# Item attention recommender scoring with neighbour embeddings and a sigmoid cosine score

A Trainium2 kernel in Tile, and a series of changes to it. Each change is traced through the code, then its result is given.

The first block walks all items in batches of two subtiles, gathers 32 neighbours each on the Pool queue, forms two small softmax attentions with VectorE and ScalarE, and stores the finished rows in the DRAM tensors `table` and `ttab`. The second block takes 128 user columns in five steps of 20 history rows: gathers into a three-deep ring `rows`, a product and a 32×32 block transpose on VectorE into `xbs`, sixteen SP DMAs into `xT`, then five matmuls of 512 columns through `w1T`, a Relu, and a second matmul that accumulates the scores of a user in one PSUM bank. Under `manual_schedule` the listed engines keep the order of the code. Waits between them come from tracked accesses, thinned by `covered` and replaced by one manual wait of `copy` on the last matmul of the step two before. A last block reduces all users to one scalar and writes the sigmoid of a cosine.

## The inputs

The reference program's inputs, by name, type and shape:

~~~text
r_history: int32 [16384, 100]
r_target: int32 [16384]
L0_rec_near_pois: int32 [50000, 32]
L0_rec_E_in: float32 [50001, 32]
L0_rec_E_out: float32 [50001, 32]
L0_rec_E_hist: float32 [50001, 64]
L0_rec_E_tgt: float32 [50001, 64]
L0_rec_W1: float32 [128, 128]
L0_rec_b1: float32 [128]
L0_rec_W2: float32 [1, 128]
~~~

## The kernel

This version passes the check below.

~~~python
import math
from contextlib import ExitStack
import concourse.bass as bass
import concourse.tile as tile
from concourse import mybir
from concourse.bass import ds
from concourse.masks import make_identity
from concourse._compat import with_exitstack
F32 = mybir.dt.float32
I32 = mybir.dt.int32
U8 = mybir.dt.uint8
E = mybir.EngineType
AF = mybir.ActivationFunctionType
ALU = mybir.AluOpType
AX = mybir.AxisListType
P = 128
ITEMS = 50001
K = 32
G = 32
DE = 64
D = 128
HID = 128
B = 16384
L = 100
EPS = 1e-8
NSUB = 17
NITER = -(-ITEMS // (P * NSUB))
ROWS = NITER * P * NSUB
UC = B // P
BSUB = 4
LQ = 20
NCH = L // LQ
Q = 4
GS = 32
COLS = 512
NG = L * P // COLS
PER = NG // NCH
W = 1 + D
M = 2
HB = 3
XB = 2
ZB = 4
LS = 4
@with_exitstack
def kernel_body(
    ctx: ExitStack,
    tc: tile.TileContext,
    history: bass.AP,
    target: bass.AP,
    near: bass.AP,
    egeo: bass.AP,
    ehist: bass.AP,
    etgt: bass.AP,
    w1: bass.AP,
    b1: bass.AP,
    w2: bass.AP,
    out: bass.AP,
):
    nc = tc.nc
    const = ctx.enter_context(tc.tile_pool(name="const", bufs=1))
    dram = ctx.enter_context(tc.tile_pool(name="dram", bufs=1, space=bass.MemoryType.DRAM))
    table = dram.tile([ROWS, W], F32, name="table")
    ttab = dram.tile([ROWS, D], F32, name="ttab")
    ident = const.tile([P, P], F32, name="ident")
    make_identity(nc, ident)
    ones = const.tile([P, P], F32, name="ones")
    nc.vector.memset(ones, 1.0)
    b1_sb = const.tile([HID, 1], F32, name="b1_sb")
    w2_sb = const.tile([HID, 1], F32, name="w2_sb")
    w1_sb = const.tile([HID, D], F32, name="w1_sb")
    w1T = const.tile([D, HID], F32, name="w1T")
    pick = const.tile([HID, NG, GS], F32, name="pick")
    scale = 1.0 / math.sqrt(G)
    near_v = near.rearrange("(i p j) k -> i p j k", p=P, j=NSUB)
    egeo_v = egeo.rearrange("(i p j) d -> i p j d", p=P, j=NSUB)
    ehist_v = ehist.rearrange("(i p j) d -> i p j d", p=P, j=NSUB)
    table_v = table.rearrange("(i p j) d -> i p j d", p=P, j=NSUB)
    ttab_v = ttab.rearrange("(i p j) d -> i p j d", p=P, j=NSUB)
    num = const.tile([P, UC], F32, name="num")
    den = const.tile([P, UC], F32, name="den")
    tsum = const.tile([P, UC], F32, name="tsum")
    tsq = const.tile([P, UC], F32, name="tsq")
    tidx = const.tile([P, UC], I32, name="tidx")
    tidf = const.tile([P, UC], F32, name="tidf")
    root = const.tile([P, UC], F32, name="root")
    part = const.tile([P, UC], F32, name="part")
    n2 = const.tile([P, UC], F32, name="n2")
    pred = const.tile([P, UC], F32, name="pred")
    res = const.tile([P, UC], F32, name="res")
    psum1 = const.tile([P, 1], F32, name="psum1")
    total = const.tile([P, 1], F32, name="total")
    n1 = const.tile([P, 1], F32, name="n1")
    hist_v = history.rearrange("(p i j) l -> i p j l", p=P, j=BSUB)
    u_in = ctx.enter_context(tc.tile_pool(name="u_in", bufs=4))
    u_t = ctx.enter_context(tc.tile_pool(name="u_t", bufs=3))
    u_h = ctx.enter_context(tc.tile_pool(name="u_h", bufs=1))
    rows = [u_h.tile([P, LQ, W], F32, name=f"h{i}") for i in range(HB)]
    hists = {}
    def history_of(i):
        hists[i] = u_in.tile([P, BSUB, L], I32, name="hidx")
        nc.sync.dma_start(hists[i], hist_v[i])
    with (
        tc.manual_schedule(engines={E.Activation, E.DVE, E.SP}),
        tc.tile_pool(name="n_in", bufs=2) as n_in,
        tc.tile_pool(name="n_v", bufs=4) as n_v,
        tc.tile_pool(name="n_p", bufs=1) as n_p,
        tc.tile_pool(name="n_s", bufs=3) as n_s,
        tc.tile_pool(name="n_ps", bufs=2, space=bass.MemoryType.PSUM) as n_ps,
    ):
        its = {}
        subs = {}
        def load(it):
            nidx = n_in.tile([P, NSUB, K], I32, name="nidx")
            nc.sync.dma_start(nidx, near_v[it])
            own = n_in.tile([P, NSUB, 2 * G], F32, name="own")
            nc.sync.dma_start(own, egeo_v[it])
            row = n_in.tile([P, NSUB, W + G], F32, name="row")
            nc.sync.dma_start(row[:, :, 1 : 1 + DE], ehist_v[it])
            its[it] = (nidx, own, row)
        def gather(b):
            v = n_v.tile([P, M, K, 2, G], F32, name="v")
            subs[b]["v"] = v
            for m, s in enumerate(subs[b]["tiles"]):
                it, j = divmod(s, NSUB)
                if j == NSUB // 2 and it + 1 < NITER:
                    load(it + 1)
                nidx = its[it][0]
                for k in range(K):
                    nc.gpsimd.indirect_dma_start(
                        out=v[:, m, k].rearrange("p t d -> p (t d)"),
                        out_offset=None,
                        in_=egeo,
                        in_offset=bass.IndirectOffsetOnAxis(ap=nidx[:, j, k : k + 1], axis=0),
                    )
        def products(b):
            n = len(subs[b]["tiles"])
            v = subs[b]["v"][:, 0:n]
            own_ps = n_ps.tile([P, M, 1, 2 * G], F32, name="own_ps")
            for m, s in enumerate(subs[b]["tiles"]):
                it, j = divmod(s, NSUB)
                nc.scalar.copy(own_ps[:, m, 0, :], its[it][1][:, j, :])
            prod = n_p.tile([P, M, K, 2, G], F32, name="prod")
            nc.vector.tensor_tensor(
                prod[:, 0:n].rearrange("p m k t d -> p m k (t d)"),
                v.rearrange("p m k t d -> p m k (t d)"),
                own_ps[:, 0:n].to_broadcast([P, n, K, 2 * G]),
                ALU.mult,
            )
            sc = n_s.tile([P, M, 2, K], F32, name="sc")
            nc.vector.tensor_reduce(
                sc[:, 0:n].rearrange("p m t k -> p m k t"), prod[:, 0:n], AX.X, ALU.add
            )
            top = n_s.tile([P, M, 2], F32, name="top")
            nc.vector.tensor_reduce(top[:, 0:n], sc[:, 0:n], AX.X, ALU.max)
            nc.vector.tensor_scalar(top[:, 0:n], top[:, 0:n], -scale, None, ALU.mult)
            ex = n_ps.tile([P, M, 2, K], F32, name="ex")
            tot = n_s.tile([P, M, 2, 1], F32, name="tot")
            for m in range(n):
                for t in range(2):
                    nc.scalar.activation(
                        ex[:, m, t, :],
                        sc[:, m, t, :],
                        AF.Exp,
                        bias=top[:, m, t : t + 1],
                        scale=scale,
                        accum_out=tot[:, m, t, :],
                    )
            subs[b]["ex"] = (ex, tot)
        def attended(b):
            n = len(subs[b]["tiles"])
            ex, tot = subs[b]["ex"]
            wv = n_p.tile([P, M, 2, G, K], F32, name="wv")
            for m in range(n):
                for t in range(2):
                    nc.vector.tensor_tensor(
                        wv[:, m, t].rearrange("p d k -> p k d"),
                        subs[b]["v"][:, m, :, t, :],
                        ex[:, m, t, :].rearrange("p (k o) -> p k o", o=1).to_broadcast([P, K, G]),
                        ALU.mult,
                    )
            nc.vector.reciprocal(tot[:, 0:n], tot[:, 0:n])
            att = n_s.tile([P, M, 2, G], F32, name="att")
            nc.vector.tensor_reduce(att[:, 0:n], wv[:, 0:n], AX.X, ALU.add)
            for m, s in enumerate(subs[b]["tiles"]):
                it, j = divmod(s, NSUB)
                nc.vector.tensor_tensor(
                    its[it][2][:, j, 1 + DE : W].rearrange("p (t d) -> p t d", t=2),
                    att[:, m],
                    tot[:, m].to_broadcast([P, 2, G]),
                    ALU.mult,
                )
        def finish(b):
            for s in subs.pop(b)["tiles"]:
                it, j = divmod(s, NSUB)
                row = its[it][2]
                if j == NSUB - 1 or (it == NITER - 1 and j == NSUB - 2):
                    j0 = NSUB - 1 if it == NITER - 1 and j == NSUB - 1 else 0
                    js = slice(j0, j + 1)
                    nc.scalar.copy(row[:, js, W : W + G], row[:, js, 1 + DE : 1 + DE + G])
                    nc.vector.tensor_reduce(row[:, js, 0], row[:, js, 1:W], AX.X, ALU.add)
                    nc.sync.dma_start(
                        ttab_v[it][:, js, DE:D], row[:, js, 1 + DE + G : W + G]
                    )
                    nc.scalar.dma_start(table_v[it][:, js, :], row[:, js, 0:W])
                if j == NSUB - 1:
                    del its[it]
        NT = NITER * NSUB
        batches = [range(s, min(s + M, NT)) for s in range(0, NT, M)]
        load(0)
        nc.sync.dma_start(b1_sb, b1.rearrange("(h o) -> h o", o=1))
        nc.sync.dma_start(w2_sb, w2.rearrange("o h -> h o"))
        nc.sync.dma_start(w1_sb, w1)
        nc.sync.dma_start(tidx, target.rearrange("(p c) -> p c", p=P))
        history_of(0)
        history_of(1)
        for b in range(len(batches) + 2):
            if b < len(batches):
                subs[b] = {"tiles": batches[b]}
                gather(b)
            if b == 1:
                nc.scalar.dma_start(ttab[0 : ITEMS - 1, 0:DE], etgt[0 : ITEMS - 1, :])
                nc.scalar.dma_start(ttab[ITEMS - 1 : ITEMS, 0:DE], etgt[ITEMS - 1 : ITEMS, :])
                nc.vector.tensor_copy(tidf, tidx)
                nc.vector.memset(pick, 0.0)
                for g in range(NG):
                    nc.vector.tensor_copy(pick[:, g, g : g + 1], w2_sb)
                w1_ps = n_ps.tile([D, HID], F32, name="w1_ps")
                nc.tensor.transpose(w1_ps, w1_sb, ident)
                nc.vector.tensor_copy(w1T, w1_ps)
            if 0 <= b - 2 < len(batches):
                attended(b - 2)
                finish(b - 2)
            if 0 <= b - 1 < len(batches):
                products(b - 1)
    with (
        tc.manual_schedule(engines={E.PE, E.Activation, E.DVE, E.SP, E.Pool}),
        tc.tile_pool(name="u_x", bufs=2) as u_x,
        tc.tile_pool(name="u_b", bufs=1) as u_b,
        tc.tile_pool(name="u_m", bufs=3) as u_m,
        tc.tile_pool(name="u_z", bufs=1) as u_z,
        tc.tile_pool(name="u_s", bufs=3) as u_s,
        tc.tile_pool(name="ps_r", bufs=2, space=bass.MemoryType.PSUM) as ps_r,
        tc.tile_pool(name="ps_t", bufs=2, space=bass.MemoryType.PSUM) as ps_t,
        tc.tile_pool(name="ps_s", bufs=2, space=bass.MemoryType.PSUM) as ps_s,
    ):
        users = {}
        landed, went, turned, moved, hid, zs = {}, {}, {}, {}, {}, {}
        bank, first, second, third = {}, {}, {}, {}
        zr = [u_z.tile([HID, 2, COLS], F32, name=f"z{i}") for i in range(ZB)]
        xbs = [u_b.tile([P, Q, LQ, GS], F32, name=f"xb{i}") for i in range(XB)]
        SYNC = mybir.DependencyInfo(
            mybir.DependencyClass.Sync, mybir.DependencyReason.DATA
        )
        def after(one, other):
            tc.add_manual_dep(one.ins, other.ins.name, SYNC, reason="waited for once for all that follows")
        def covered(one, other):
            tc.declare_no_dep(one.ins, other.ins, reason="a later wait or one engine's order covers it")
        def target_rows(c):
            t = u_t.tile([P, D], F32, name="t")
            nc.gpsimd.indirect_dma_start(
                out=t,
                out_offset=None,
                in_=ttab[0:ITEMS, :],
                in_offset=bass.IndirectOffsetOnAxis(ap=tidx[:, c : c + 1], axis=0),
            )
            users[c] = {"t": t, "hidx": hists[c // BSUB][:, c % BSUB, :]}
        def target_work(c):
            u = users[c]
            t = u["t"]
            u["tp"] = ps_t.tile([P, 1, D], F32, name="tp")
            nc.scalar.copy(u["tp"][:, 0, :], t)
            nc.vector.tensor_reduce(tsum[:, c : c + 1], t, AX.X, ALU.add)
            junk = u_t.tile([P, D], F32, name="junk", bufs=1)
            nc.scalar.activation(junk, t, AF.Square, accum_out=tsq[:, c : c + 1])
            keep = u_s.tile([P, L], F32, name="keep")
            idf = u_s.tile([P, L], F32, name="idf", bufs=1)
            nc.vector.tensor_copy(idf, u["hidx"])
            nc.vector.tensor_scalar(keep, idf, 0.0, None, ALU.not_equal)
            nc.vector.scalar_tensor_tensor(
                keep, idf, tidf[:, c : c + 1], keep, ALU.not_equal, ALU.mult
            )
            u["keep"] = keep
            u["hsum"] = u_s.tile([P, L], F32, name="hsum")
        def gather(s):
            c, k = divmod(s, NCH)
            for q in range(LQ):
                l = k * LQ + q
                landed[s, q] = nc.gpsimd.indirect_dma_start(
                    out=rows[s % HB][:, q, :],
                    out_offset=None,
                    in_=table,
                    in_offset=bass.IndirectOffsetOnAxis(
                        ap=users[c]["hidx"][:, l : l + 1], axis=0
                    ),
                )
        def blocks(s):
            c, k = divmod(s, NCH)
            u = users[c]
            h = rows[s % HB]
            x = u_x.tile([P, LQ, D], F32, name="x")
            made = nc.vector.tensor_tensor(
                x,
                h[:, :, 1:W],
                u["tp"].to_broadcast([P, LQ, D]),
                ALU.mult,
            )
            copy = nc.vector.tensor_copy(
                u["hsum"][:, k * LQ : (k + 1) * LQ], h[:, :, 0:1].rearrange("p q o -> p (q o)")
            )
            for q in range(LQ - 1):
                gone = landed.pop((s, q))
                covered(made, gone)
                covered(copy, gone)
            xb = xbs[s % XB]
            turn = nc.vector.transpose(
                xb.rearrange("p b q j -> p q b j"), x.rearrange("p q (b i) -> p q b i", b=Q)
            )
            if s >= XB:
                after(copy, first.pop(s - XB))
                for r in range(s - XB, -1, -XB):
                    for other in went[r]:
                        covered(turn, other)
            turned[s] = xb
        def move(s):
            xb = turned.pop(s)
            xT = u_m.tile([D, Q, LQ * GS], F32, name="xT")
            went[s] = [
                nc.sync.dma_start(
                    xT[b * GS : (b + 1) * GS, a, :],
                    xb[a * GS : (a + 1) * GS, b].rearrange("p q j -> p (q j)"),
                )
                for b in range(Q)
                for a in range(Q)
            ]
            moved[s] = xT.rearrange("d a n -> d (a n)")
        def hidden(n):
            s, m = divmod(n, PER)
            if n % 2 == 0:
                hid[n // 2] = ps_r.tile([HID, 2, COLS], F32, name="z_ps")
            one = nc.tensor.matmul(
                hid[n // 2][:, n % 2, :],
                w1T,
                moved[s][:, m * COLS : (m + 1) * COLS],
                start=True,
                stop=True,
            )
            if m == PER - 1:
                first[s] = one
                moved.pop(s)
        def relu(pair):
            zs[pair] = zr[pair % ZB]
            second[pair] = nc.scalar.activation(zs[pair], hid.pop(pair), AF.Relu, bias=b1_sb)
            if pair >= ZB:
                covered(second[pair], second.pop(pair - ZB))
                covered(second[pair], third.pop(2 * (pair - ZB)))
                covered(second[pair], third.pop(2 * (pair - ZB) + 1))
        def scored(n):
            c, g = divmod(n, NG)
            if g == 0:
                bank[c] = ps_s.tile([GS, COLS], F32, name="bank")
            third[n] = nc.tensor.matmul(
                bank[c], pick[:, g, :], zs[n // 2][:, n % 2, :], start=g == 0, stop=g == NG - 1
            )
            if n % 2 == 1:
                zs.pop(n // 2)
        def weights(c):
            flat = u_t.tile([GS, COLS], F32, name="flat", bufs=2)
            nc.vector.transpose(
                flat.rearrange("p (g n) -> p n g", g=GS), bank.pop(c).rearrange("p (n j) -> p n j", j=GS)
            )
            score = u_s.tile([P, L], F32, name="score")
            of = flat[:, 0 : Q * L].rearrange("p (k a q) -> p k a q", k=NCH, a=Q)
            for a in range(Q):
                nc.sync.dma_start(
                    score[a * GS : (a + 1) * GS, :].rearrange("p (k q) -> p k q", k=NCH), of[:, :, a, :]
                )
            users[c]["score"] = score
        def ended(c):
            u = users.pop(c)
            ea = u_s.tile([P, L], F32, name="ea", bufs=2)
            nc.scalar.activation(ea, u["score"], AF.Exp)
            u["ea"] = ea
            return u
        def summed(c, u):
            ea = u["ea"]
            nc.vector.tensor_tensor(ea, ea, u["keep"], ALU.mult)
            nc.vector.tensor_reduce(den[:, c : c + 1], ea, AX.X, ALU.add)
            nc.vector.tensor_tensor(ea, ea, u["hsum"], ALU.mult)
            nc.vector.tensor_reduce(num[:, c : c + 1], ea, AX.X, ALU.add)
        USERS = UC
        last = USERS * NCH
        groups = USERS * NG
        target_rows(0)
        target_work(0)
        for s in range(last + 3):
            c, k = divmod(s, NCH)
            if s < last:
                if k == 0 and c % BSUB == 2 and 0 < c // BSUB and c // BSUB + 1 < UC // BSUB:
                    history_of(c // BSUB + 1)
                if k == 1 and c + 1 < USERS:
                    target_rows(c + 1)
                gather(s)
                blocks(s)
                move(s)
                if k == 3 and c + 1 < USERS:
                    target_work(c + 1)
            for m in range(PER):
                n = s * PER + m
                if n < groups:
                    hidden(n)
                    if n % 2 == 1:
                        relu(n // 2)
                if 0 <= n - LS < groups:
                    scored(n - LS)
            done, left = divmod(s - NCH, NCH)
            if 0 <= done < USERS and left == 1:
                weights(done)
            if 0 <= done < USERS and left == 2:
                summed(done, ended(done))
    with (
        tc.manual_schedule(engines={E.PE, E.Activation, E.DVE, E.SP, E.Pool}),
        tc.tile_pool(name="f_p", bufs=1, space=bass.MemoryType.PSUM) as f_p,
    ):
        nc.scalar.activation(root, den, AF.Sqrt)
        nc.vector.tensor_scalar(n2, tsq, EPS * EPS, None, ALU.max)
        nc.scalar.activation(n2, n2, AF.Sqrt)
        nc.vector.reciprocal(root, root)
        nc.vector.tensor_tensor(part, num, root, ALU.mult)
        nc.vector.tensor_reduce(psum1, part, AX.X, ALU.add)
        s_ps = f_p.tile([P, 1], F32, name="s_ps")
        nc.tensor.matmul(s_ps, ones, psum1, start=True, stop=True)
        nc.vector.tensor_copy(total, s_ps)
        nc.vector.tensor_tensor(n1, total, total, ALU.mult)
        nc.vector.tensor_scalar(n1, n1, float(D), EPS * EPS, ALU.mult, ALU.max)
        nc.scalar.activation(n1, n1, AF.Sqrt)
        nc.vector.tensor_scalar(pred, tsum, total, None, ALU.mult)
        nc.vector.tensor_scalar(n2, n2, n1, None, ALU.mult)
        nc.vector.reciprocal(n2, n2)
        nc.vector.tensor_tensor(pred, pred, n2, ALU.mult)
        nc.scalar.activation(res, pred, AF.Sigmoid)
        nc.sync.dma_start(out.rearrange("(p c) -> p c", p=P), res)
def kernel(
    r_history,
    r_target,
    L0_rec_near_pois,
    L0_rec_E_in,
    L0_rec_E_out,
    L0_rec_E_hist,
    L0_rec_E_tgt,
    L0_rec_W1,
    L0_rec_b1,
    L0_rec_W2,
):
    import numpy as _np
    import concourse.bacc as _bacc
    import concourse.tile as _tile
    from concourse import mybir as _mybir
    from concourse.bass_utils import run_bass_kernel_spmd as _run
    near = _np.asarray(L0_rec_near_pois)
    pad = _np.full((ROWS - near.shape[0], K), ITEMS - 1, dtype=near.dtype)
    egeo = _np.zeros((ROWS, 2 * G), dtype=_np.asarray(L0_rec_E_in).dtype)
    egeo[:ITEMS, :G] = L0_rec_E_in
    egeo[:ITEMS, G:] = L0_rec_E_out
    ehist = _np.zeros((ROWS, DE), dtype=_np.asarray(L0_rec_E_hist).dtype)
    ehist[:ITEMS] = L0_rec_E_hist
    given = {
        "history": r_history,
        "target": r_target,
        "near": _np.concatenate([near, pad], axis=0),
        "egeo": egeo,
        "ehist": ehist,
        "etgt": L0_rec_E_tgt,
        "w1": L0_rec_W1,
        "b1": L0_rec_b1,
        "w2": L0_rec_W2,
    }
    nc = _bacc.Bacc("TRN2", target_bir_lowering=False, num_devices=1)
    arrays, args = {}, []
    for name, a in given.items():
        a = _np.ascontiguousarray(a)
        arrays[f"in_{name}_dram"] = a
        args.append(
            nc.dram_tensor(
                f"in_{name}_dram", a.shape, _mybir.dt.from_np(a.dtype), kind="ExternalInput"
            ).ap()
        )
    args.append(nc.dram_tensor("out_0_dram", (B,), F32, kind="ExternalOutput").ap())
    with _tile.TileContext(nc) as tc:
        kernel_body(tc, *args)
    r = _run(nc, [arrays], core_ids=[0])
    return r.results[0]["out_0_dram"]
~~~

## The check

Each version is built for the chip and then run in the instruction-level simulator with its race detector on. The run must end, and the outputs must be finite and agree with the reference within bounds. A version can fail by a data race (a PSUM bank conflict among them), a semaphore race, a deadlock, NaN or inf, wrong values, a read of memory that it has not written, or a refusal by the build. The simulator fills memory that was never written with NaN and refuses most reads of bytes that still belong to an earlier tile. Tile gives a tile its slot at its first write; tiles of one tag take their slots in the order in which the code first writes them, while other ready work may be reordered; a deadlock over slots is found when the kernel is built.

## Change 1, to the kernel above

~~~diff
--- before.py
+++ after.py
@@ -239,8 +239,7 @@
         tc.tile_pool(name="u_m", bufs=3) as u_m,
         tc.tile_pool(name="u_z", bufs=1) as u_z,
         tc.tile_pool(name="u_s", bufs=3) as u_s,
-        tc.tile_pool(name="ps_r", bufs=2, space=bass.MemoryType.PSUM) as ps_r,
-        tc.tile_pool(name="ps_t", bufs=2, space=bass.MemoryType.PSUM) as ps_t,
+        tc.tile_pool(name="ps_r", bufs=3, space=bass.MemoryType.PSUM) as ps_r,
         tc.tile_pool(name="ps_s", bufs=2, space=bass.MemoryType.PSUM) as ps_s,
     ):
         users = {}
@@ -267,8 +266,6 @@
         def target_work(c):
             u = users[c]
             t = u["t"]
-            u["tp"] = ps_t.tile([P, 1, D], F32, name="tp")
-            nc.scalar.copy(u["tp"][:, 0, :], t)
             nc.vector.tensor_reduce(tsum[:, c : c + 1], t, AX.X, ALU.add)
             junk = u_t.tile([P, D], F32, name="junk", bufs=1)
             nc.scalar.activation(junk, t, AF.Square, accum_out=tsq[:, c : c + 1])
@@ -301,7 +298,7 @@
             made = nc.vector.tensor_tensor(
                 x,
                 h[:, :, 1:W],
-                u["tp"].to_broadcast([P, LQ, D]),
+                u["t"].rearrange("p (o d) -> p o d", o=1).to_broadcast([P, LQ, D]),
                 ALU.mult,
             )
             copy = nc.vector.tensor_copy(
~~~

The change drops the PSUM tile `tp` and its ScalarE copy, lets the product in `blocks` read the target row `t` from SBUF directly, and gives `ps_r` three slots. Two things are to be checked: whether `ps_r` and `ps_s` together fit the eight PSUM banks, and whether each `t` stays in its `u_t` slot, with its gather waited for, until the user's last `blocks` has read it.

A `z_ps` tile is `[HID, 2, COLS]` in F32, 4 KiB per partition or two 2 KiB banks, so three slots take six banks. A `bank` tile has 512 F32 columns, one bank, and `ps_s` holds two. With `ps_t` gone the sum is 6 + 2 = 8, the number of banks that the Trainium skill (PSUM — Partial Sum Buffer) gives per partition. `n_ps` closed with the first block.

The gather in `target_rows(c)` writes `t` in step 5c - 4, and `made` reads it in steps 5c to 5c + 4. `covered` is called with the gathers in `landed`, the DMAs in `went` and the entries of `second` and `third`, never with this gather, so every DVE read of `t` keeps its wait for the gather.

`u_t` has three slots for `t`. The gather for c reuses the slot of c - 3, whose last reader is `blocks` in step 5(c - 3) + 4 = 5c - 11, seven steps before the gather. The slot wait points back in the code and closes no circle. The rearranged `t` has the shape `[P, 1, D]` that `tp` had, so the product is the same.

Verdict: it passes the check.

Result: the version passed the check.

## Change 2, to the kernel above

~~~diff
--- before.py
+++ after.py
@@ -311,15 +311,10 @@
                 gone = landed.pop((s, q))
                 covered(made, gone)
                 covered(copy, gone)
-            xb = xbs[s % XB]
-            turn = nc.vector.transpose(
+            xb = u_b.tile([P, Q, LQ, GS], F32, name="xb")
+            nc.vector.transpose(
                 xb.rearrange("p b q j -> p q b j"), x.rearrange("p q (b i) -> p q b i", b=Q)
             )
-            if s >= XB:
-                after(copy, first.pop(s - XB))
-                for r in range(s - XB, -1, -XB):
-                    for other in went[r]:
-                        covered(turn, other)
             turned[s] = xb
         def move(s):
             xb = turned.pop(s)
~~~

The change takes `xb` as a fresh tile from `u_b`, which has one slot, and removes the manual wait on `first` and the `covered` declarations for `turn`. Two things are to be checked: whether every transpose waits for all sixteen DMAs of the previous `move` before it writes the slot, and whether that single slot can always be released without waiting on work ordered behind the transpose.

`u_b` has `bufs=1` and every step takes a tile named `xb` from it, so step s writes the bytes of step s - 1. Those bytes are read by the sixteen DMAs of `move(s - 1)`. No `covered` call names the transpose any more, so tracking holds it until each of the sixteen has raised its semaphore by the full 16, by which time its source has been read. The `xbs` tiles are named but never written, so they take no slot.

The slot is freed by DMAs written one step earlier. They wait for the transpose of step s - 1 and for an `xT` slot. `u_m` has three, so that slot is the one of step s - 4, freed by its five `hidden` matmuls. On SP they stand behind older moves, `history_of` loads and the score copies of `weights`, whose `bank` was filled in an earlier step. Each of these waits points to code written before the transpose, and the engines keep code order under `manual_schedule`, so no circle can form.

Verdict: it passes the check.

Result: the version passed the check.

## Change 3, on top of change 1

~~~diff
--- before.py
+++ after.py
@@ -39,7 +39,6 @@
 M = 2
 HB = 3
 XB = 2
-ZB = 4
 LS = 4
 @with_exitstack
 def kernel_body(
@@ -234,24 +233,17 @@
                 products(b - 1)
     with (
         tc.manual_schedule(engines={E.PE, E.Activation, E.DVE, E.SP, E.Pool}),
-        tc.tile_pool(name="u_x", bufs=2) as u_x,
-        tc.tile_pool(name="u_b", bufs=1) as u_b,
+        tc.tile_pool(name="u_x", bufs=1) as u_x,
+        tc.tile_pool(name="u_b", bufs=XB) as u_b,
         tc.tile_pool(name="u_m", bufs=3) as u_m,
-        tc.tile_pool(name="u_z", bufs=1) as u_z,
+        tc.tile_pool(name="u_z", bufs=4) as u_z,
         tc.tile_pool(name="u_s", bufs=3) as u_s,
         tc.tile_pool(name="ps_r", bufs=3, space=bass.MemoryType.PSUM) as ps_r,
         tc.tile_pool(name="ps_s", bufs=2, space=bass.MemoryType.PSUM) as ps_s,
     ):
         users = {}
         landed, went, turned, moved, hid, zs = {}, {}, {}, {}, {}, {}
-        bank, first, second, third = {}, {}, {}, {}
-        zr = [u_z.tile([HID, 2, COLS], F32, name=f"z{i}") for i in range(ZB)]
-        xbs = [u_b.tile([P, Q, LQ, GS], F32, name=f"xb{i}") for i in range(XB)]
-        SYNC = mybir.DependencyInfo(
-            mybir.DependencyClass.Sync, mybir.DependencyReason.DATA
-        )
-        def after(one, other):
-            tc.add_manual_dep(one.ins, other.ins.name, SYNC, reason="waited for once for all that follows")
+        bank = {}
         def covered(one, other):
             tc.declare_no_dep(one.ins, other.ins, reason="a later wait or one engine's order covers it")
         def target_rows(c):
@@ -308,15 +300,13 @@
                 gone = landed.pop((s, q))
                 covered(made, gone)
                 covered(copy, gone)
-            xb = xbs[s % XB]
+            xb = u_b.tile([P, Q, LQ, GS], F32, name="xb")
             turn = nc.vector.transpose(
                 xb.rearrange("p b q j -> p q b j"), x.rearrange("p q (b i) -> p q b i", b=Q)
             )
             if s >= XB:
-                after(copy, first.pop(s - XB))
-                for r in range(s - XB, -1, -XB):
-                    for other in went[r]:
-                        covered(turn, other)
+                for other in went.pop(s - XB)[:-1]:
+                    covered(turn, other)
             turned[s] = xb
         def move(s):
             xb = turned.pop(s)
@@ -341,21 +331,18 @@
                 start=True,
                 stop=True,
             )
+            for other in went[s][:-1]:
+                covered(one, other)
             if m == PER - 1:
-                first[s] = one
                 moved.pop(s)
         def relu(pair):
-            zs[pair] = zr[pair % ZB]
-            second[pair] = nc.scalar.activation(zs[pair], hid.pop(pair), AF.Relu, bias=b1_sb)
-            if pair >= ZB:
-                covered(second[pair], second.pop(pair - ZB))
-                covered(second[pair], third.pop(2 * (pair - ZB)))
-                covered(second[pair], third.pop(2 * (pair - ZB) + 1))
+            zs[pair] = u_z.tile([HID, 2, COLS], F32, name="z")
+            nc.scalar.activation(zs[pair], hid.pop(pair), AF.Relu, bias=b1_sb)
         def scored(n):
             c, g = divmod(n, NG)
             if g == 0:
                 bank[c] = ps_s.tile([GS, COLS], F32, name="bank")
-            third[n] = nc.tensor.matmul(
+            nc.tensor.matmul(
                 bank[c], pick[:, g, :], zs[n // 2][:, n % 2, :], start=g == 0, stop=g == NG - 1
             )
             if n % 2 == 1:
~~~

The change replaces the `xbs` and `zr` rings with pool tiles, removes the manual waits, and declares `turn` and each `hidden` matmul independent of all but the last DMA in `went`. Two things are to be checked: whether each matmul still waits for every DMA that writes the `xT` columns it reads, and whether `turn` writes `xb` only after all reads of its slot have ended.

DMA (b, a) of `move(s)` fills columns 640a to 640a + 639 on 32 partitions, and the last in the list is b = 3, a = 3, with columns 1920 to 2559. The `m == 0` matmul reads columns 0 to 511. Its edges run to positions 0, 4, 8 and 12, all in `went[s][:-1]`, and `covered(one, other)` removes all four. To position 15 it has no edge, since it reads none of those columns. The same holds for `m` = 1 and 2, which end at column 1535.

So what matmul 0 still needs, `w1T` and a PSUM slot among it, does not depend on the gathers, transpose or DMAs of step 0. PE starts it before any DMA has written `xT`. The bytes of that `u_m` slot were in use by the pools of the first block and still belong to an earlier tile, so the read is refused. On a chip the matmul would consume stale data.

At the second place `turn` writes a new tile of `u_b`, whose slot is given up only after the DMAs of `went[s - XB]` have read it, so that slot is safe.

Verdict: it reads memory that it has not written, or goes out of bounds.

Result: the version read memory that it had not written, or went out of bounds.

~~~text
RuntimeError: Attempt to read data for sbuf tensor xT_43320 (id: 1480) accessed memory that's potentially conflicting with
  - row_38438 (line 116, id: 1308)
~~~

## Change 4, on top of change 2

~~~diff
--- before.py
+++ after.py
@@ -38,8 +38,6 @@
 W = 1 + D
 M = 2
 HB = 3
-XB = 2
-ZB = 4
 LS = 4
 @with_exitstack
 def kernel_body(
@@ -234,27 +232,17 @@
                 products(b - 1)
     with (
         tc.manual_schedule(engines={E.PE, E.Activation, E.DVE, E.SP, E.Pool}),
-        tc.tile_pool(name="u_x", bufs=2) as u_x,
-        tc.tile_pool(name="u_b", bufs=1) as u_b,
+        tc.tile_pool(name="u_x", bufs=1) as u_x,
+        tc.tile_pool(name="u_b", bufs=2) as u_b,
         tc.tile_pool(name="u_m", bufs=3) as u_m,
-        tc.tile_pool(name="u_z", bufs=1) as u_z,
+        tc.tile_pool(name="u_z", bufs=4) as u_z,
         tc.tile_pool(name="u_s", bufs=3) as u_s,
-        tc.tile_pool(name="ps_r", bufs=2, space=bass.MemoryType.PSUM) as ps_r,
-        tc.tile_pool(name="ps_t", bufs=2, space=bass.MemoryType.PSUM) as ps_t,
+        tc.tile_pool(name="ps_r", bufs=3, space=bass.MemoryType.PSUM) as ps_r,
         tc.tile_pool(name="ps_s", bufs=2, space=bass.MemoryType.PSUM) as ps_s,
     ):
         users = {}
-        landed, went, turned, moved, hid, zs = {}, {}, {}, {}, {}, {}
-        bank, first, second, third = {}, {}, {}, {}
-        zr = [u_z.tile([HID, 2, COLS], F32, name=f"z{i}") for i in range(ZB)]
-        xbs = [u_b.tile([P, Q, LQ, GS], F32, name=f"xb{i}") for i in range(XB)]
-        SYNC = mybir.DependencyInfo(
-            mybir.DependencyClass.Sync, mybir.DependencyReason.DATA
-        )
-        def after(one, other):
-            tc.add_manual_dep(one.ins, other.ins.name, SYNC, reason="waited for once for all that follows")
-        def covered(one, other):
-            tc.declare_no_dep(one.ins, other.ins, reason="a later wait or one engine's order covers it")
+        turned, moved, hid, zs = {}, {}, {}, {}
+        bank = {}
         def target_rows(c):
             t = u_t.tile([P, D], F32, name="t")
             nc.gpsimd.indirect_dma_start(
@@ -267,8 +255,6 @@
         def target_work(c):
             u = users[c]
             t = u["t"]
-            u["tp"] = ps_t.tile([P, 1, D], F32, name="tp")
-            nc.scalar.copy(u["tp"][:, 0, :], t)
             nc.vector.tensor_reduce(tsum[:, c : c + 1], t, AX.X, ALU.add)
             junk = u_t.tile([P, D], F32, name="junk", bufs=1)
             nc.scalar.activation(junk, t, AF.Square, accum_out=tsq[:, c : c + 1])
@@ -285,7 +271,7 @@
             c, k = divmod(s, NCH)
             for q in range(LQ):
                 l = k * LQ + q
-                landed[s, q] = nc.gpsimd.indirect_dma_start(
+                nc.gpsimd.indirect_dma_start(
                     out=rows[s % HB][:, q, :],
                     out_offset=None,
                     in_=table,
@@ -298,19 +284,15 @@
             u = users[c]
             h = rows[s % HB]
             x = u_x.tile([P, LQ, D], F32, name="x")
-            made = nc.vector.tensor_tensor(
+            nc.vector.tensor_tensor(
                 x,
                 h[:, :, 1:W],
-                u["tp"].to_broadcast([P, LQ, D]),
+                u["t"].rearrange("p (o d) -> p o d", o=1).to_broadcast([P, LQ, D]),
                 ALU.mult,
             )
-            copy = nc.vector.tensor_copy(
+            nc.vector.tensor_copy(
                 u["hsum"][:, k * LQ : (k + 1) * LQ], h[:, :, 0:1].rearrange("p q o -> p (q o)")
             )
-            for q in range(LQ - 1):
-                gone = landed.pop((s, q))
-                covered(made, gone)
-                covered(copy, gone)
             xb = u_b.tile([P, Q, LQ, GS], F32, name="xb")
             nc.vector.transpose(
                 xb.rearrange("p b q j -> p q b j"), x.rearrange("p q (b i) -> p q b i", b=Q)
@@ -319,20 +301,18 @@
         def move(s):
             xb = turned.pop(s)
             xT = u_m.tile([D, Q, LQ * GS], F32, name="xT")
-            went[s] = [
-                nc.sync.dma_start(
-                    xT[b * GS : (b + 1) * GS, a, :],
-                    xb[a * GS : (a + 1) * GS, b].rearrange("p q j -> p (q j)"),
-                )
-                for b in range(Q)
-                for a in range(Q)
-            ]
+            for b in range(Q):
+                for a in range(Q):
+                    nc.sync.dma_start(
+                        xT[b * GS : (b + 1) * GS, a, :],
+                        xb[a * GS : (a + 1) * GS, b].rearrange("p q j -> p (q j)"),
+                    )
             moved[s] = xT.rearrange("d a n -> d (a n)")
         def hidden(n):
             s, m = divmod(n, PER)
             if n % 2 == 0:
                 hid[n // 2] = ps_r.tile([HID, 2, COLS], F32, name="z_ps")
-            one = nc.tensor.matmul(
+            nc.tensor.matmul(
                 hid[n // 2][:, n % 2, :],
                 w1T,
                 moved[s][:, m * COLS : (m + 1) * COLS],
@@ -340,20 +320,15 @@
                 stop=True,
             )
             if m == PER - 1:
-                first[s] = one
                 moved.pop(s)
         def relu(pair):
-            zs[pair] = zr[pair % ZB]
-            second[pair] = nc.scalar.activation(zs[pair], hid.pop(pair), AF.Relu, bias=b1_sb)
-            if pair >= ZB:
-                covered(second[pair], second.pop(pair - ZB))
-                covered(second[pair], third.pop(2 * (pair - ZB)))
-                covered(second[pair], third.pop(2 * (pair - ZB) + 1))
+            zs[pair] = u_z.tile([HID, 2, COLS], F32, name="z")
+            nc.scalar.activation(zs[pair], hid.pop(pair), AF.Relu, bias=b1_sb)
         def scored(n):
             c, g = divmod(n, NG)
             if g == 0:
                 bank[c] = ps_s.tile([GS, COLS], F32, name="bank")
-            third[n] = nc.tensor.matmul(
+            nc.tensor.matmul(
                 bank[c], pick[:, g, :], zs[n // 2][:, n % 2, :], start=g == 0, stop=g == NG - 1
             )
             if n % 2 == 1:
~~~

The change removes `covered` and all dependency bookkeeping, takes `z` as a fresh pool tile, multiplies by `t` from SBUF instead of `tp`, and resizes `u_x`, `u_b`, `u_z` and `ps_r`. Two things are to be checked: whether the four `z` slots let `relu` proceed without waiting on `scored` matmuls ordered later, and whether `ps_r` with three slots and `ps_s` fit PSUM.

`relu(pair)` is written at n = 2·pair + 1 and takes the slot of pair - 4. That tile is read by `scored(2 * pair - 8)` and `scored(2 * pair - 7)`. With `LS` = 4 these are written at n = 2·pair - 4 and 2·pair - 3, before `hidden(2 * pair)`. The slot wait points to PE work already in front, so `relu` never waits on anything behind it.

A `z_ps` tile of 1024 F32 takes two banks and three slots take six; `bank` takes one bank in each of two slots. The sum is eight, all that PSUM has, and `ps_t` is gone.

With `covered` gone every tracked wait stays in force. The product and the copy into `hsum` wait for all twenty gathers, and each transpose waits for the sixteen DMAs of step s - 2, whose `u_b` slot it reuses. The one slot of `u_x` is freed by the transpose of step s - 1, earlier on the same engine. `t` is held in one of three `u_t` slots until its last `blocks`. All these waits reach back to earlier code.

Verdict: it passes the check.

Result: the version passed the check.

## Change 5, on top of change 4

~~~diff
--- before.py
+++ after.py
@@ -38,6 +38,7 @@
 W = 1 + D
 M = 2
 HB = 3
+XB = 2
 LS = 4
 @with_exitstack
 def kernel_body(
@@ -57,8 +58,11 @@
     nc = tc.nc
     const = ctx.enter_context(tc.tile_pool(name="const", bufs=1))
     dram = ctx.enter_context(tc.tile_pool(name="dram", bufs=1, space=bass.MemoryType.DRAM))
-    table = dram.tile([ROWS, W], F32, name="table")
+    table = nc.dram_tensor("table_0", [ROWS, W], F32, kind="Internal").ap()
     ttab = dram.tile([ROWS, D], F32, name="ttab")
+    theres = [
+        nc.dram_tensor(f"there{i}", [Q, GS, Q, LQ * GS], F32, kind="Internal").ap() for i in range(XB)
+    ]
     ident = const.tile([P, P], F32, name="ident")
     make_identity(nc, ident)
     ones = const.tile([P, P], F32, name="ones")
@@ -232,17 +236,20 @@
                 products(b - 1)
     with (
         tc.manual_schedule(engines={E.PE, E.Activation, E.DVE, E.SP, E.Pool}),
-        tc.tile_pool(name="u_x", bufs=1) as u_x,
-        tc.tile_pool(name="u_b", bufs=2) as u_b,
+        tc.tile_pool(name="u_x", bufs=2) as u_x,
+        tc.tile_pool(name="u_b", bufs=1) as u_b,
         tc.tile_pool(name="u_m", bufs=3) as u_m,
-        tc.tile_pool(name="u_z", bufs=4) as u_z,
+        tc.tile_pool(name="u_z", bufs=1) as u_z,
         tc.tile_pool(name="u_s", bufs=3) as u_s,
-        tc.tile_pool(name="ps_r", bufs=3, space=bass.MemoryType.PSUM) as ps_r,
+        tc.tile_pool(name="ps_r", bufs=2, space=bass.MemoryType.PSUM) as ps_r,
+        tc.tile_pool(name="ps_t", bufs=2, space=bass.MemoryType.PSUM) as ps_t,
         tc.tile_pool(name="ps_s", bufs=2, space=bass.MemoryType.PSUM) as ps_s,
     ):
         users = {}
-        turned, moved, hid, zs = {}, {}, {}, {}
+        landed, turned, moved, hid, zs = {}, {}, {}, {}, {}
         bank = {}
+        def covered(one, other):
+            tc.declare_no_dep(one.ins, other.ins, reason="a later wait or one engine's order covers it")
         def target_rows(c):
             t = u_t.tile([P, D], F32, name="t")
             nc.gpsimd.indirect_dma_start(
@@ -271,7 +278,7 @@
             c, k = divmod(s, NCH)
             for q in range(LQ):
                 l = k * LQ + q
-                nc.gpsimd.indirect_dma_start(
+                landed[s, q] = nc.gpsimd.indirect_dma_start(
                     out=rows[s % HB][:, q, :],
                     out_offset=None,
                     in_=table,
@@ -284,15 +291,19 @@
             u = users[c]
             h = rows[s % HB]
             x = u_x.tile([P, LQ, D], F32, name="x")
-            nc.vector.tensor_tensor(
+            made = nc.vector.tensor_tensor(
                 x,
                 h[:, :, 1:W],
                 u["t"].rearrange("p (o d) -> p o d", o=1).to_broadcast([P, LQ, D]),
                 ALU.mult,
             )
-            nc.vector.tensor_copy(
+            copy = nc.vector.tensor_copy(
                 u["hsum"][:, k * LQ : (k + 1) * LQ], h[:, :, 0:1].rearrange("p q o -> p (q o)")
             )
+            for q in range(LQ - 1):
+                gone = landed.pop((s, q))
+                covered(made, gone)
+                covered(copy, gone)
             xb = u_b.tile([P, Q, LQ, GS], F32, name="xb")
             nc.vector.transpose(
                 xb.rearrange("p b q j -> p q b j"), x.rearrange("p q (b i) -> p q b i", b=Q)
@@ -300,14 +311,15 @@
             turned[s] = xb
         def move(s):
             xb = turned.pop(s)
-            xT = u_m.tile([D, Q, LQ * GS], F32, name="xT")
-            for b in range(Q):
-                for a in range(Q):
-                    nc.sync.dma_start(
-                        xT[b * GS : (b + 1) * GS, a, :],
-                        xb[a * GS : (a + 1) * GS, b].rearrange("p q j -> p (q j)"),
-                    )
-            moved[s] = xT.rearrange("d a n -> d (a n)")
+            there = theres[s % XB]
+            for a in range(Q):
+                nc.sync.dma_start(
+                    there[:, :, a, :].rearrange("b i n -> i b n"),
+                    xb[a * GS : (a + 1) * GS].rearrange("p b q j -> p b (q j)"),
+                )
+            xT = u_m.tile([D, Q * LQ * GS], F32, name="xT")
+            nc.sync.dma_start(xT, there.rearrange("b i a n -> (b i) (a n)"))
+            moved[s] = xT
         def hidden(n):
             s, m = divmod(n, PER)
             if n % 2 == 0:
~~~

The change routes `move` through DRAM buffers `theres`, makes `table` a plain DRAM tensor, restores `covered` for the gathers, and resizes `u_x`, `u_b`, `u_z` and `ps_r`. Two things are to be checked: whether DMAs through `theres` and `table` are ordered write before read and read before overwrite, and whether `u_z`'s one slot is freed by `scored` without waiting on work behind the next `relu`.

Each store in `move` writes a quarter of `theres[s % XB]`, the load reads all of it, and the stores of step s + 2 overwrite it. Tracked accesses to the one tensor order load after stores and the next stores after the load. The 24 DMAs that fill `table` and the gathers from it share a tensor too. These hold.

`manual_schedule` keeps PE, Activation and DVE in code order, and `u_z` has one slot. In step 7 (n = 35 to 39) `relu(19)` stands at n = 39 and needs the slot of pair 18. Its readers are `scored(36)` and `scored(37)`, written at n = 40 and 41, in step 8. On PE `scored(36)` stands behind `hidden(40)`, which reads the `xT` of step 8 and so needs `blocks(8)` on DVE.

DVE has `summed(0)` in front of `blocks(8)`, because 7 - `NCH` = 2 calls it at the end of step 7. `summed(0)` needs `ea` from the Exp in `ended(0)`, and on Activation that Exp is written after `relu(19)`. The circle is closed: the only slot is never given up.

Verdict: it deadlocks.

Result: the version deadlocked.

~~~text
DeadlockException: Deadlock detected!
Tile z_43984 (needed by I-43985, InstActivation from kernel.py::338) is waiting for a slot of tag 'z' (without tag= or offset=, a tile's tag is its name) of pool 'u_z' (bufs=1); all of that tag's slots are held by z_43977.
If the tiles on a line above must be live at the same time, raise bufs= for their tag or give some of them another tag.
  line 470, in kernel: with _tile.TileContext(nc) as tc:
~~~

## Change 6, on top of change 1

~~~diff
--- before.py
+++ after.py
@@ -59,8 +59,11 @@
     nc = tc.nc
     const = ctx.enter_context(tc.tile_pool(name="const", bufs=1))
     dram = ctx.enter_context(tc.tile_pool(name="dram", bufs=1, space=bass.MemoryType.DRAM))
-    table = dram.tile([ROWS, W], F32, name="table")
+    table = nc.dram_tensor("table_0", [ROWS, W], F32, kind="Internal").ap()
     ttab = dram.tile([ROWS, D], F32, name="ttab")
+    theres = [
+        nc.dram_tensor(f"there{i}", [Q, GS, Q, LQ * GS], F32, kind="Internal").ap() for i in range(XB)
+    ]
     ident = const.tile([P, P], F32, name="ident")
     make_identity(nc, ident)
     ones = const.tile([P, P], F32, name="ones")
@@ -320,16 +323,16 @@
             turned[s] = xb
         def move(s):
             xb = turned.pop(s)
-            xT = u_m.tile([D, Q, LQ * GS], F32, name="xT")
-            went[s] = [
-                nc.sync.dma_start(
-                    xT[b * GS : (b + 1) * GS, a, :],
-                    xb[a * GS : (a + 1) * GS, b].rearrange("p q j -> p (q j)"),
+            there = theres[s % XB]
+            for a in range(Q):
+                one = nc.sync.dma_start(
+                    there[:, :, a, :].rearrange("b i n -> i b n"),
+                    xb[a * GS : (a + 1) * GS].rearrange("p b q j -> p b (q j)"),
                 )
-                for b in range(Q)
-                for a in range(Q)
-            ]
-            moved[s] = xT.rearrange("d a n -> d (a n)")
+                went.setdefault(s, []).append(one)
+            xT = u_m.tile([D, Q * LQ * GS], F32, name="xT")
+            nc.sync.dma_start(xT, there.rearrange("b i a n -> (b i) (a n)"))
+            moved[s] = xT
         def hidden(n):
             s, m = divmod(n, PER)
             if n % 2 == 0:
@@ -341,8 +344,9 @@
                 start=True,
                 stop=True,
             )
+            if m == 0:
+                first[s] = one
             if m == PER - 1:
-                first[s] = one
                 moved.pop(s)
         def relu(pair):
             zs[pair] = zr[pair % ZB]
~~~

The change routes `move` through DRAM buffers `theres` with one load of `xT`, makes `table` a plain DRAM tensor, and records the `m == 0` matmul as `first[s]`. Two things are to be checked: whether that matmul's completion implies all four reads of `xbs` in `went[s]` have ended, and whether accesses to `theres` and `table` are ordered although neither comes from a tile pool.

One DMA loads the whole of `xT`, 128 partitions by 2560 columns, so the `m == 0` matmul, which reads columns 0 to 511, waits for that DMA entire. The load reads all of `there`. The four stores, one for each `a`, write `there[:, :, a, :]`, so the load waits for all four completion counts. A store whose data has landed has finished reading `xb`. The chain stores, load, matmul thus makes `first[s]` follow all of `went[s]`, and `copy` in step s + 2 waits for it ahead of `turn` on DVE.

`there` and `table` are named tensors, and tracking goes by the tensor and region that an instruction touches. The load after the stores is a read after write. The stores of step s + 2 into the same `theres[s % XB]` are a write after read on the load of step s, written two steps earlier, so SP waits backwards only. The 24 writes through `table_v` and the gathers with `in_=table` share one tensor, and the gathers wait for those writes.

Verdict: it passes the check.

Result: the version passed the check.

## Change 7, on top of change 4

~~~diff
--- before.py
+++ after.py
@@ -38,6 +38,7 @@
 W = 1 + D
 M = 2
 HB = 3
+XB = 2
 LS = 4
 @with_exitstack
 def kernel_body(
@@ -57,8 +58,11 @@
     nc = tc.nc
     const = ctx.enter_context(tc.tile_pool(name="const", bufs=1))
     dram = ctx.enter_context(tc.tile_pool(name="dram", bufs=1, space=bass.MemoryType.DRAM))
-    table = dram.tile([ROWS, W], F32, name="table")
+    table = nc.dram_tensor("table_0", [ROWS, W], F32, kind="Internal").ap()
     ttab = dram.tile([ROWS, D], F32, name="ttab")
+    theres = [
+        nc.dram_tensor(f"there{i}", [Q, GS, Q, LQ * GS], F32, kind="Internal").ap() for i in range(XB)
+    ]
     ident = const.tile([P, P], F32, name="ident")
     make_identity(nc, ident)
     ones = const.tile([P, P], F32, name="ones")
@@ -233,7 +237,7 @@
     with (
         tc.manual_schedule(engines={E.PE, E.Activation, E.DVE, E.SP, E.Pool}),
         tc.tile_pool(name="u_x", bufs=1) as u_x,
-        tc.tile_pool(name="u_b", bufs=2) as u_b,
+        tc.tile_pool(name="u_b", bufs=XB) as u_b,
         tc.tile_pool(name="u_m", bufs=3) as u_m,
         tc.tile_pool(name="u_z", bufs=4) as u_z,
         tc.tile_pool(name="u_s", bufs=3) as u_s,
@@ -241,8 +245,10 @@
         tc.tile_pool(name="ps_s", bufs=2, space=bass.MemoryType.PSUM) as ps_s,
     ):
         users = {}
-        turned, moved, hid, zs = {}, {}, {}, {}
+        landed, turned, moved, hid, zs = {}, {}, {}, {}, {}
         bank = {}
+        def covered(one, other):
+            tc.declare_no_dep(one.ins, other.ins, reason="a later wait or one engine's order covers it")
         def target_rows(c):
             t = u_t.tile([P, D], F32, name="t")
             nc.gpsimd.indirect_dma_start(
@@ -271,7 +277,7 @@
             c, k = divmod(s, NCH)
             for q in range(LQ):
                 l = k * LQ + q
-                nc.gpsimd.indirect_dma_start(
+                landed[s, q] = nc.gpsimd.indirect_dma_start(
                     out=rows[s % HB][:, q, :],
                     out_offset=None,
                     in_=table,
@@ -284,15 +290,19 @@
             u = users[c]
             h = rows[s % HB]
             x = u_x.tile([P, LQ, D], F32, name="x")
-            nc.vector.tensor_tensor(
+            made = nc.vector.tensor_tensor(
                 x,
                 h[:, :, 1:W],
                 u["t"].rearrange("p (o d) -> p o d", o=1).to_broadcast([P, LQ, D]),
                 ALU.mult,
             )
-            nc.vector.tensor_copy(
+            copy = nc.vector.tensor_copy(
                 u["hsum"][:, k * LQ : (k + 1) * LQ], h[:, :, 0:1].rearrange("p q o -> p (q o)")
             )
+            for q in range(LQ - 1):
+                gone = landed.pop((s, q))
+                covered(made, gone)
+                covered(copy, gone)
             xb = u_b.tile([P, Q, LQ, GS], F32, name="xb")
             nc.vector.transpose(
                 xb.rearrange("p b q j -> p q b j"), x.rearrange("p q (b i) -> p q b i", b=Q)
@@ -300,14 +310,15 @@
             turned[s] = xb
         def move(s):
             xb = turned.pop(s)
-            xT = u_m.tile([D, Q, LQ * GS], F32, name="xT")
-            for b in range(Q):
-                for a in range(Q):
-                    nc.sync.dma_start(
-                        xT[b * GS : (b + 1) * GS, a, :],
-                        xb[a * GS : (a + 1) * GS, b].rearrange("p q j -> p (q j)"),
-                    )
-            moved[s] = xT.rearrange("d a n -> d (a n)")
+            there = theres[s % XB]
+            for a in range(Q):
+                nc.sync.dma_start(
+                    there[:, :, a, :].rearrange("b i n -> i b n"),
+                    xb[a * GS : (a + 1) * GS].rearrange("p b q j -> p b (q j)"),
+                )
+            xT = u_m.tile([D, Q * LQ * GS], F32, name="xT")
+            nc.sync.dma_start(xT, there.rearrange("b i a n -> (b i) (a n)"))
+            moved[s] = xT
         def hidden(n):
             s, m = divmod(n, PER)
             if n % 2 == 0:
~~~

The change routes `move` through DRAM buffers `theres`, makes `table` a plain DRAM tensor, and declares `made` and `copy` independent of all but the last gather of a step. Two things are to be checked: whether waiting for that last gather guarantees that all `LQ` gathers into `rows` have landed, and whether writes and reads of `theres` and `table` are ordered, reuse after `XB` steps included.

The twenty gathers of a step are issued in order from the Pool queue. `covered` strikes out q = 0 to 18 and leaves q = 19, whose row both `made` and `copy` read, so both still wait for its full 16. The Trainium skill (DMA: Bandwidth & Descriptors) states that a software-generated DMA posts its increment from all 16 engines whatever its shape, and that each increment lands only after every earlier write of that engine. The full count of the twentieth therefore means that the first nineteen have landed in `rows`.

The four stores of `move(s)` write the quarters of `theres[s % XB]` and the load reads all of it, so the tracked overlap makes the load wait for all four. `move(s + 2)` writes the same tensor and waits for that load, a wait two steps back in the code. `table` is one tensor under `table_v` and under the gathers, so its 24 writes precede them by the same tracking. `u_b` keeps two slots, `xb` carries no `covered` edge, and `u_z` keeps four slots, freed by `scored` matmuls written before the `relu` that reuses them.

Verdict: it passes the check.

Result: the version passed the check.

## Change 8, on top of change 1

~~~diff
--- before.py
+++ after.py
@@ -59,8 +59,11 @@
     nc = tc.nc
     const = ctx.enter_context(tc.tile_pool(name="const", bufs=1))
     dram = ctx.enter_context(tc.tile_pool(name="dram", bufs=1, space=bass.MemoryType.DRAM))
-    table = dram.tile([ROWS, W], F32, name="table")
+    table = nc.dram_tensor("table_0", [ROWS, W], F32, kind="Internal").ap()
     ttab = dram.tile([ROWS, D], F32, name="ttab")
+    theres = [
+        nc.dram_tensor(f"there{i}", [Q, GS, Q, LQ * GS], F32, kind="Internal").ap() for i in range(XB)
+    ]
     ident = const.tile([P, P], F32, name="ident")
     make_identity(nc, ident)
     ones = const.tile([P, P], F32, name="ones")
@@ -341,8 +344,9 @@
                 start=True,
                 stop=True,
             )
+            if m == 0:
+                first[s] = one
             if m == PER - 1:
-                first[s] = one
                 moved.pop(s)
         def relu(pair):
             zs[pair] = zr[pair % ZB]
~~~

The change makes `table` a plain DRAM tensor, declares `theres` without using it, and records the `m == 0` matmul as `first[s]`. Two things are to be checked: whether the gathers from `table` wait for all of its writes, and whether the recorded matmul cannot complete before all sixteen DMAs in `went[s]` have read the `xbs` buffer that `turn` later overwrites.

`finish` writes `table` through `table_v` with 24 DMAs, one for each of the first 22 iterations and two for the last, and every gather of `gather(s)` names `in_=table`. All touch one tensor, and tracking goes by the tensor accessed, so the gathers wait for the writes. `theres` is never read or written.

`move(s)` still issues sixteen DMAs from `xbs[s % XB]`. The `m == 0` matmul reads `xT` columns 0 to 511, and block `a` = 0 alone spans columns 0 to 639. Its waits are therefore on positions 0, 4, 8 and 12 of `went[s]`. Position 12 runs on the same 16 engines as the rest, and its increments land after their earlier writes, so positions 0 to 12 are settled. Positions 13 to 15 are not.

`copy` in step 2 waits for matmul 0 and for no later matmul of step 0, and `covered(turn, other)` has removed the edges from `turn` to all sixteen. Position 13, which reads partitions 32 to 63 of `xbs[0]` at `b` = 3, may be in flight when `turn` writes all 128 partitions of that buffer. No wait orders the two.

Verdict: it fails with a data race.

Result: the version failed with a data race.

~~~text
RaceCondition: Single-core race (core 0)
WRITE(xb0_43245) without proper synchronization with prior op READ(xb0_43245) that updates DMAHW2_49 to 288, but this WRITE only waited on DMAHW2_49 >= 272. The prior op is SDMA packets on HWDGE queue of SP (qSPDynamicHW) engines 0,1,2,3,4,5,6,7,8,9,10,11,12,13,14,15 (#112 on engine 0).
Prior Instruction I-43338 :  SP DMACopy wait:S[DMAHW2_49]>=272 out=[dt.float32@xT_43324_set+246400:[[2560, 32], [1, 640]]] in=[dt.float32@xb0_43245_set+83840:[[2560, 32], [1, 640]]] queue=qSPDynamicHW mode=Copy oob_is_err=True cce_op=AluOpType.bypass single_packet=False ant_dge_precooked=False  update:S[DMAHW2_49]+=16
[cut]
~~~

## Change 9, on top of change 1

~~~diff
--- before.py
+++ after.py
@@ -39,7 +39,6 @@
 M = 2
 HB = 3
 XB = 2
-ZB = 4
 LS = 4
 @with_exitstack
 def kernel_body(
@@ -234,24 +233,17 @@
                 products(b - 1)
     with (
         tc.manual_schedule(engines={E.PE, E.Activation, E.DVE, E.SP, E.Pool}),
-        tc.tile_pool(name="u_x", bufs=2) as u_x,
-        tc.tile_pool(name="u_b", bufs=1) as u_b,
+        tc.tile_pool(name="u_x", bufs=1) as u_x,
+        tc.tile_pool(name="u_b", bufs=XB) as u_b,
         tc.tile_pool(name="u_m", bufs=3) as u_m,
-        tc.tile_pool(name="u_z", bufs=1) as u_z,
+        tc.tile_pool(name="u_z", bufs=4) as u_z,
         tc.tile_pool(name="u_s", bufs=3) as u_s,
         tc.tile_pool(name="ps_r", bufs=3, space=bass.MemoryType.PSUM) as ps_r,
         tc.tile_pool(name="ps_s", bufs=2, space=bass.MemoryType.PSUM) as ps_s,
     ):
         users = {}
         landed, went, turned, moved, hid, zs = {}, {}, {}, {}, {}, {}
-        bank, first, second, third = {}, {}, {}, {}
-        zr = [u_z.tile([HID, 2, COLS], F32, name=f"z{i}") for i in range(ZB)]
-        xbs = [u_b.tile([P, Q, LQ, GS], F32, name=f"xb{i}") for i in range(XB)]
-        SYNC = mybir.DependencyInfo(
-            mybir.DependencyClass.Sync, mybir.DependencyReason.DATA
-        )
-        def after(one, other):
-            tc.add_manual_dep(one.ins, other.ins.name, SYNC, reason="waited for once for all that follows")
+        bank = {}
         def covered(one, other):
             tc.declare_no_dep(one.ins, other.ins, reason="a later wait or one engine's order covers it")
         def target_rows(c):
@@ -308,15 +300,13 @@
                 gone = landed.pop((s, q))
                 covered(made, gone)
                 covered(copy, gone)
-            xb = xbs[s % XB]
+            xb = u_b.tile([P, Q, LQ, GS], F32, name="xb")
             turn = nc.vector.transpose(
                 xb.rearrange("p b q j -> p q b j"), x.rearrange("p q (b i) -> p q b i", b=Q)
             )
             if s >= XB:
-                after(copy, first.pop(s - XB))
-                for r in range(s - XB, -1, -XB):
-                    for other in went[r]:
-                        covered(turn, other)
+                for other in went.pop(s - XB)[:-1]:
+                    covered(turn, other)
             turned[s] = xb
         def move(s):
             xb = turned.pop(s)
@@ -342,20 +332,15 @@
                 stop=True,
             )
             if m == PER - 1:
-                first[s] = one
                 moved.pop(s)
         def relu(pair):
-            zs[pair] = zr[pair % ZB]
-            second[pair] = nc.scalar.activation(zs[pair], hid.pop(pair), AF.Relu, bias=b1_sb)
-            if pair >= ZB:
-                covered(second[pair], second.pop(pair - ZB))
-                covered(second[pair], third.pop(2 * (pair - ZB)))
-                covered(second[pair], third.pop(2 * (pair - ZB) + 1))
+            zs[pair] = u_z.tile([HID, 2, COLS], F32, name="z")
+            nc.scalar.activation(zs[pair], hid.pop(pair), AF.Relu, bias=b1_sb)
         def scored(n):
             c, g = divmod(n, NG)
             if g == 0:
                 bank[c] = ps_s.tile([GS, COLS], F32, name="bank")
-            third[n] = nc.tensor.matmul(
+            nc.tensor.matmul(
                 bank[c], pick[:, g, :], zs[n // 2][:, n % 2, :], start=g == 0, stop=g == NG - 1
             )
             if n % 2 == 1:
~~~

The change replaces the `xbs` and `zr` rings with tiles from `u_b` and `u_z`, removes the manual waits, and declares `turn` independent of all but the last DMA in `went[s - XB]`. Two things are to be checked: whether `turn` starts only after all sixteen of those DMAs have read the slot, and whether the four `z` slots are released by `scored` matmuls ordered before the `relu` that reuses them.

`u_b` has `bufs=XB`, two slots, so the tile of step s takes the bytes read by the sixteen DMAs of `move(s - 2)`. `turn` writes a new tile on that slot, which is given up only after the DMAs that read it, the sixteenth included, so `turn` waits for its full 16. All sixteen move 32 partitions by 640 elements, so each is split over the same 16 engines of the SP queue. The last one's increment on each engine lands only after that engine's earlier writes. Its full count means that all sixteen transfers have landed and so have been read. The `hidden` matmuls keep every edge to the DMAs that write their columns.

`relu(pair)` takes the `z` slot of pair - 4, read by `scored(2 * pair - 8)` and `scored(2 * pair - 7)`. With `LS` = 4 those stand at n = 2·pair - 4 and 2·pair - 3, before `hidden(2 * pair)` on PE, so the wait reaches back. `u_x` with one slot is freed by the transpose of step s - 1, ahead of `made` on the same engine. No wait points forward.

Verdict: it passes the check.

Result: the version passed the check.

## Change 10, on top of change 6

~~~diff
--- before.py
+++ after.py
@@ -344,9 +344,8 @@
                 start=True,
                 stop=True,
             )
-            if m == 0:
+            if m == PER - 1:
                 first[s] = one
-            if m == PER - 1:
                 moved.pop(s)
         def relu(pair):
             zs[pair] = zr[pair % ZB]
~~~

The change records the `m == PER - 1` matmul as `first[s]` instead of the `m == 0` one, with `move` still going through `theres`. Two things are to be checked: whether that matmul's completion implies that every DMA in `went[s]` has finished reading its `xbs` buffer, and whether `copy` can wait for it without a cycle through work that DVE or PE has ordered behind it.

`hidden(5 * s + 4)` reads columns 2048 to 2559 of `xT`, which one load DMA wrote whole from `there`. The matmul waits for that load, and the load waits for the four stores that fill the quarters of `there`. A store that has landed its data has read its part of `xbs[s % XB]`. All four entries of `went[s]` have thus finished reading when the `m == PER - 1` matmul completes, and `copy` stands before `turn` on DVE.

`copy` in step s waits for a matmul written in step s - 2. On PE that matmul has in front of it older `hidden` and `scored` work and the first block's transpose of `w1_sb`. Its `ps_r` slot, one of three, is freed by the `relu` three pairs before. Its `xT` comes from the transpose of step s - 2. The `scored` matmuls need `relu` results of older pairs, and an Exp in front of those waits for score copies and a `bank` from earlier steps. Every edge runs to code above `copy`, and each engine keeps code order, so no circle passes through it.

Verdict: it passes the check.

Result: the version passed the check.
